# A change to a kernel

A Trainium2 kernel in raw Bass. Each change is traced through the code before it is run; then its result is given, and at the end why.

## The inputs

From the reference program:

~~~python
kernel_name = 'mk_xattn_seq_d4_seqx_r4_5f992f'
~~~

The reference program's inputs, by name, type and shape:

~~~text
x: float32 [16, 256, 256]
ctx_2048: float32 [16, 77, 512]
mask_S_fk1: float32 [256]
mask_S_fk0: float32 [256]
L0_xattn_wq: float32 [256, 256]
L0_xattn_wk: float32 [512, 64]
L0_xattn_wv: float32 [512, 64]
L0_xattn_wo: float32 [256, 256]
L0_xattn_norm_w: float32 [256]
L1_xattn_Wq: float32 [256, 1024]
L1_xattn_Wk: float32 [512, 1024]
L1_xattn_Wv: float32 [512, 1024]
L1_xattn_Wo: float32 [1024, 256]
L1_xattn_bo: float32 [256]
L1_xattn_token_indices_A: int32 [2]
L1_xattn_token_indices_B: int32 [2]
L2_xattn_Wq: float32 [256, 1024]
L2_xattn_Wk: float32 [512, 1024]
L2_xattn_Wv: float32 [512, 1024]
L2_xattn_Wo: float32 [1024, 256]
L2_xattn_bo: float32 [256]
L2_xattn_token_indices_A: int32 [2]
L2_xattn_token_indices_B: int32 [2]
L3_xattn_Wq: float32 [256, 1024]
L3_xattn_Wk: float32 [512, 1024]
L3_xattn_Wv: float32 [512, 1024]
L3_xattn_Wo: float32 [1024, 256]
L3_xattn_bo: float32 [256]
L3_xattn_token_indices_A: int32 [2]
L3_xattn_token_indices_B: int32 [2]
~~~

## The kernel

This version passes the check below.

~~~python
from contextlib import ExitStack
import concourse.bass as bass
from concourse import mybir
F32 = mybir.dt.float32
F32R = mybir.dt.float32r
I32 = mybir.dt.int32
ALU = mybir.AluOpType
ACT = mybir.ActivationFunctionType
AX = mybir.AxisListType
P = 128
LAYERS = 4
B, SQ, C = 16, 256, 256
SK, E = 77, 512
HEADS, HD = 16, 64
HD0, KVH0 = 16, 4
REP0 = HEADS // KVH0
CT, ET, QT = C // P, E // P, SQ // P
GB = 4
GROUPS = B // GB
GK, GQ = GB * SK, GB * SQ
HH = HEADS // 2
FLAT = HH * SK
HFLAT = FLAT // 2
FT = (FLAT + P - 1) // P
LAST = FLAT - (FT - 1) * P
HALVES = LAYERS * 2
UNITS = HALVES * GROUPS
ITEMS = GB * QT
MT = HEADS * HD // P
HMT = MT // 2
MATS = 2 * (LAYERS - 1)
N_G = HH * CT
N_U = GB * FT // 2
RCH = 512
EPS = 1e-5
SUPPRESS = 20.0
SCALE = HD ** -0.5
SCALE0 = HD0 ** -0.5
KV0_DMAS = KVH0 * 2 * REP0
def rows_of(t):
    return LAST if t == FT - 1 else P
def build(nc, xT, ctxT, wkv0, wkv, wheads, normw, bo, masks, tokens, outT):
    kv_dram = nc.dram_tensor("kv_dram", (UNITS, 2, P, HH * GK), F32, kind="Internal").ap()
    base_dram = nc.dram_tensor("base_dram", (UNITS, C, GQ), F32, kind="Internal").ap()
    query_dram = nc.dram_tensor("query_dram", (UNITS, C, GQ), F32, kind="Internal").ap()
    w_dram = nc.dram_tensor("w_dram", (HALVES, 2, HD, HH * C), F32, kind="Internal").ap()
    with ExitStack() as whole:
        def sb(name, shape, dt):
            return whole.enter_context(nc.sbuf_tensor(name, shape, dt))
        def sem(name):
            return whole.enter_context(nc.semaphore(name))
        ident = sb("ident", [P, P], F32)
        bo_sb = sb("bo_sb", [P, HALVES, CT], F32)
        key_is = sb("key_is", [4, LAYERS, GK], F32R)
        penalty = sb("penalty", [4, SQ], F32R)
        stored = [sem(f"stored{b}") for b in range(GB)]
        with ExitStack() as part:
            prepare(nc, part, xT, ctxT, wkv0, wkv, wheads, normw, bo, masks, tokens,
                    kv_dram, base_dram, query_dram, w_dram, ident, bo_sb, key_is, penalty, stored)
        with ExitStack() as part:
            attend(nc, part, kv_dram, base_dram, query_dram, w_dram,
                   ident, bo_sb, key_is, penalty, stored, outT)
def prepare(nc, ctx, xT, ctxT, wkv0, wkv, wheads, normw, bo, masks, tokens,
            kv_dram, base_dram, query_dram, w_dram, ident, bo_sb, key_is, penalty, stored):
    def sb(name, shape, dt):
        return ctx.enter_context(nc.sbuf_tensor(name, shape, dt))
    def sem(name):
        return ctx.enter_context(nc.semaphore(name))
    ctx_raw = sb("ctx_raw", [P, ET, B * SK], F32)
    ctx_hi = sb("ctx_hi", [P, ET, B * SK], F32R)
    ctx_lo = sb("ctx_lo", [P, ET, B * SK], F32R)
    w0_raw = sb("w0_raw", [P, ET, P], F32)
    w0_hi = sb("w0_hi", [P, ET, P], F32R)
    w0_lo = sb("w0_lo", [P, ET, P], F32R)
    w_raw = sb("w_raw", [P, ET, MT * P], F32)
    w_hi = [sb(f"w_hi{m}", [P, ET, MT * P], F32R) for m in range(2)]
    w_lo = [sb(f"w_lo{m}", [P, ET, MT * P], F32R) for m in range(2)]
    kv_hi = sb("kv_hi", [P, 2, HMT, GK], F32R)
    kv_lo = sb("kv_lo", [P, 2, HMT, GK], F32R)
    xr = sb("xr", [P, CT, RCH], F32)
    xsq = sb("xsq", [P, CT, RCH], F32)
    ms = sb("ms", [P, RCH], F32)
    root = sb("root", [P, RCH], F32)
    inv = sb("inv", [P, RCH], F32)
    corr = sb("corr", [P, RCH], F32)
    inv2 = sb("inv2", [P, RCH], F32)
    ones = sb("ones", [P, P], F32)
    kv_scale = sb("kv_scale", [P, 1], F32)
    nw = sb("nw", [P, CT], F32)
    nw2 = sb("nw2", [P, CT], F32)
    tok = sb("tok", [4, (LAYERS - 1) * 4], I32)
    tokf = sb("tokf", [4, (LAYERS - 1) * 4], F32)
    wrap = sb("wrap", [4, (LAYERS - 1) * 4], F32)
    keyno = sb("keyno", [4, SK], F32)
    rowno = sb("rowno", [4, 1], F32)
    sel = sb("sel", [4, 8], F32)
    is_a = sb("is_a", [4, SK], F32)
    is_b = sb("is_b", [4, SK], F32)
    other = sb("other", [4, SK], F32)
    mrow = sb("mrow", [4, SQ], F32)
    mhi = sb("mhi", [4, SQ], F32R)
    mlo = sb("mlo", [4, SQ], F32)
    ps = ctx.enter_context(nc.psum_tensor("proj_ps", [P, 8, 512], F32))
    small_in = sem("small_in")
    ctx_in = sem("ctx_in")
    w0_in = sem("w0_in")
    w_in = sem("w_in")
    w_copied = sem("w_copied")
    xr_in = sem("xr_in")
    xn_out = sem("xn_out")
    kv_out = [sem(f"kv_out{h}") for h in range(2)]
    consts = sem("consts")
    ctx_hi_done = sem("ctx_hi_done")
    ctx_lo_done = sem("ctx_lo_done")
    w0_hi_done = sem("w0_hi_done")
    w_hi_done = sem("w_hi_done")
    w_lo_done = sem("w_lo_done")
    squared = sem("squared")
    summed = sem("summed")
    ms_done = sem("ms_done")
    rooted = sem("rooted")
    xn_done = sem("xn_done")
    projected = sem("projected")
    kv_scaled = sem("kv_scaled")
    hi_done = sem("hi_done")
    lo_done = sem("lo_done")
    dve_step = sem("dve_step")
    x_v = xT.rearrange("(c p) q -> p c q", p=P)
    CPG = GQ // RCH
    block = ctx.enter_context(nc.Block())
    @block.gpsimd
    def _(pool):
        nc.gpsimd.memset(ones[:], 1.0).then_inc(consts, 1)
        nc.gpsimd.memset(ident[:], 0.0).then_inc(consts, 1)
        nc.gpsimd.iota(keyno[:], pattern=[[1, SK]], base=0, channel_multiplier=0,
                       allow_small_or_imprecise_dtypes=True).then_inc(consts, 1)
        nc.gpsimd.iota(rowno[:], pattern=[[0, 1]], base=0, channel_multiplier=1,
                       allow_small_or_imprecise_dtypes=True).then_inc(consts, 1)
        pool.wait_ge(consts, 4)
        nc.gpsimd.affine_select(out=ident[:], in_=ident[:], compare_op=ALU.not_equal, fill=1.0, base=0,
                                pattern=[[-1, P]], channel_multiplier=1).then_inc(consts, 1)
    @block.sync
    def _(sp):
        sp.dma_start(ctx_raw[:], ctxT.rearrange("(e p) k -> p e k", p=P)).then_inc(ctx_in, 16)
        sp.dma_start(w0_raw[:], wkv0.rearrange("(e p) n -> p e n", p=P)).then_inc(w0_in, 16)
        sp.dma_start(xr[:], x_v[:, :, 0:RCH]).then_inc(xr_in, 16)
        sp.dma_start(nw[:], normw).then_inc(small_in, 16)
        sp.dma_start(bo_sb[:].rearrange("p l c -> p (l c)"), bo).then_inc(small_in, 16)
        for r in range(4):
            sp.dma_start(mrow[r:r + 1, :], masks[r // 2:r // 2 + 1, :]).then_inc(small_in, 16)
            sp.dma_start(tok[r:r + 1, :], tokens).then_inc(small_in, 16)
        for g in range(GROUPS):
            for c in range(CT):
                sp.dma_start(base_dram[g, c * P:(c + 1) * P, :],
                             xT[c * P:(c + 1) * P, g * GQ:(g + 1) * GQ]).then_inc(stored[g], 16)
        sp.dma_start(w_dram, wheads).then_inc(w_copied, 16)
        sp.wait_ge(lo_done, GROUPS)
        for kv in range(2):
            for h in range(HEADS):
                for part, src in enumerate((kv_hi, kv_lo)):
                    r = kv * HD + (h // REP0) * HD0
                    u, s = (h // HH) * GROUPS, h % HH
                    sp.dma_start(
                        kv_dram[u:u + GROUPS, kv, part * HD:part * HD + HD0,
                                s * GK:(s + 1) * GK].rearrange("u p n -> p u n"),
                        src[r:r + HD0, 0, :, :].bitcast(F32)).then_inc(kv_out[kv], 16)
        def matrix(j, m, chunks):
            following = sp.snap((j + 1) % MATS)
            sp.wait_ge(w_lo_done, j + 1)
            sp.dma_start(w_raw[:], wkv[following].rearrange("(e p) n -> p e n", p=P)).then_inc(w_in, 16)
            with sp.Fori(0, GROUPS) as g:
                for half in range(2):
                    sp.wait_ge(lo_done, (j * GROUPS + g) * MT + (GROUPS + HMT * (half + 1)))
                    u = (j - m) * GROUPS + g + (2 + half) * GROUPS
                    for part, src in enumerate((kv_hi, kv_lo)):
                        for odd in range(2):
                            sp.dma_start(
                                kv_dram[u, m, part * HD:(part + 1) * HD, :].rearrange(
                                    "p (t s n) -> p t s n", t=HMT, s=2)[:, :, odd, :],
                                src[odd * HD:(odd + 1) * HD, half, :, :].bitcast(F32)
                            ).then_inc(kv_out[half], 16)
                if chunks:
                    n = m * GROUPS + g
                    nxt = sp.snap((n + 1) % (GROUPS * CPG))
                    group, place = sp.snap(n // CPG), sp.snap(n % CPG)
                    sp.wait_ge(xn_done, n + 1)
                    sp.dma_start(query_dram[group].rearrange("(c p) q -> p c q", p=P)[
                        :, :, bass.ds(place * RCH, RCH)], xr[:]).then_inc(xn_out, 16)
                    sp.wait_ge(xn_out, n * 16 + 16)
                    sp.dma_start(xr[:], x_v[:, :, bass.ds(nxt * RCH, RCH)]).then_inc(xr_in, 16)
        for m in range(2):
            matrix(m, m, True)
        with sp.Fori(1, LAYERS - 1) as l:
            for m in range(2):
                matrix(l * 2 + m, m, False)
        for half in range(2):
            sp.wait_ge(kv_out[half], 16 * (2 * HEADS + 4 * MATS * GROUPS))
        for g in range(GROUPS):
            sp.wait_ge(stored[g], 32)
        sp.wait_ge(xn_out, 16 * GROUPS * CPG)
        sp.wait_ge(xr_in, 16 * (GROUPS * CPG + 1))
        sp.wait_ge(w_copied, 16)
        sp.wait_ge(w_in, 16 * (MATS + 1))
    def matrices(eng, split, job):
        def matrix(j, m, chunks):
            for late in range(2):
                with eng.Fori(late * 2, late * 2 + 2) as g:
                    job(j, m, g, chunks)
                if not late:
                    split(j + 1, 1 - m)
        for m in range(2):
            matrix(m, m, True)
        with eng.Fori(1, LAYERS - 1) as l:
            for m in range(2):
                matrix(l * 2 + m, m, False)
    @block.scalar
    def _(act):
        def split(j, m):
            act.wait_ge(w_in, j * 16 + 16)
            for e in range(ET):
                last = nc.scalar.copy(w_hi[m][:, e, :], w_raw[:, e, :])
            last.then_inc(w_hi_done, 1)
        def job(j, m, g, chunks):
            n = j * GROUPS + g
            for mt in range(MT):
                if chunks and mt == 0:
                    act.wait_ge(xr_in, n * 16 + 16)
                    nc.scalar.activation(xsq[:], xr[:], ACT.Square).then_inc(squared, 1)
                if chunks and mt == 2:
                    act.wait_ge(ms_done, n + 1)
                    nc.scalar.activation(root[:], ms[:], ACT.Sqrt).then_inc(rooted, 1)
                act.wait_ge(projected, n * MT + (GROUPS + mt + 1))
                if mt % HMT == 0:
                    act.wait_ge(kv_out[mt // HMT], n * 64 + 16 * 2 * HEADS)
                dst, src = kv_hi[:, mt // HMT, mt % HMT, :], ps[:, mt % 4, 0:GK]
                if m == 0:
                    ins = nc.scalar.mul(dst, src, SCALE)
                else:
                    ins = nc.scalar.copy(dst, src)
                ins.then_inc(hi_done, 1)
        act.dma_start(w_raw[:], wkv[0].rearrange("(e p) n -> p e n", p=P)).then_inc(w_in, 16)
        act.wait_ge(w0_in, 16)
        nc.scalar.copy(w0_hi[:], w0_raw[:]).then_inc(w0_hi_done, 1)
        act.wait_ge(ctx_in, 16)
        for e in range(ET):
            nc.scalar.copy(ctx_hi[:, e, :], ctx_raw[:, e, :]).then_inc(ctx_hi_done, 1)
        split(0, 0)
        act.wait_ge(kv_scaled, 1)
        for g in range(GROUPS):
            act.wait_ge(projected, g + 1)
            nc.scalar.mul(kv_hi[:, 0, g, :], ps[:, g, 0:GK], kv_scale[:]).then_inc(hi_done, 1)
        for kv in range(2):
            act.wait_ge(kv_out[kv], 16 * 2 * HEADS)
        matrices(act, split, job)
    @block.vector
    def _(dve):
        steps = [0]
        def then_wait(ins):
            steps[0] += 1
            ins.then_inc(dve_step, 1)
            dve.wait_ge(dve_step, steps[0])
        def split(j, m):
            dve.wait_ge(w_hi_done, j + 1)
            nc.vector.tensor_tensor(w_lo[m][:], w_raw[:], w_hi[m][:].bitcast(F32),
                                    ALU.subtract).then_inc(w_lo_done, 1)
        def tile_lo(n, mt, m):
            dve.wait_ge(hi_done, n * MT + (GROUPS + mt + 1))
            dst, src = kv_lo[:, mt // HMT, mt % HMT, :], ps[:, mt % 4, 0:GK]
            hi = kv_hi[:, mt // HMT, mt % HMT, :].bitcast(F32)
            if m == 0:
                ins = nc.vector.scalar_tensor_tensor(dst, src, SCALE, hi, ALU.mult, ALU.subtract)
            else:
                ins = nc.vector.tensor_tensor(dst, src, hi, ALU.subtract)
            ins.then_inc(lo_done, 1)
        nc.vector.memset(kv_scale[0:HD, :], SCALE).then_inc(kv_scaled, 1)
        nc.vector.memset(kv_scale[HD:P, :], 1.0).then_inc(kv_scaled, 1)
        dve.wait_ge(w0_hi_done, 1)
        nc.vector.tensor_tensor(w0_lo[:], w0_raw[:], w0_hi[:].bitcast(F32), ALU.subtract)
        for e in range(ET):
            dve.wait_ge(ctx_hi_done, e + 1)
            nc.vector.tensor_tensor(ctx_lo[:, e, :], ctx_raw[:, e, :], ctx_hi[:, e, :].bitcast(F32),
                                    ALU.subtract).then_inc(ctx_lo_done, 1)
        split(0, 0)
        dve.wait_ge(kv_scaled, 2)
        for g in range(GROUPS):
            dve.wait_ge(hi_done, g + 1)
            nc.vector.scalar_tensor_tensor(kv_lo[:, 0, g, :], ps[:, g, 0:GK], kv_scale[:],
                                           kv_hi[:, 0, g, :].bitcast(F32),
                                           ALU.mult, ALU.subtract).then_inc(lo_done, 1)
        dve.wait_ge(small_in, 16 * 10)
        dve.wait_ge(consts, 5)
        then_wait(nc.vector.tensor_scalar(nw2[:], nw[:], SCALE0 / SCALE, None, ALU.mult))
        then_wait(nc.vector.tensor_scalar(sel[:, 0:1], rowno[:], 2.0, None, ALU.is_lt))
        then_wait(nc.vector.tensor_scalar(sel[:, 1:2], rowno[:], 2.0, None, ALU.is_ge))
        then_wait(nc.vector.tensor_scalar(sel[:, 4:5], rowno[:], 0.0, None, ALU.is_equal))
        then_wait(nc.vector.tensor_scalar(sel[:, 2:3], rowno[:], 2.0, sel[:, 4:5], ALU.is_equal, ALU.add))
        then_wait(nc.vector.tensor_scalar(sel[:, 3:4], sel[:, 2:3], -1.0, 1.0, ALU.mult, ALU.add))
        then_wait(nc.vector.tensor_scalar(mrow[:], mrow[:], -1.0, 1.0, ALU.mult, ALU.add))
        then_wait(nc.vector.tensor_scalar(mrow[:], mrow[:], -SUPPRESS, None, ALU.mult))
        then_wait(nc.vector.tensor_copy(mhi[:], mrow[:]))
        then_wait(nc.vector.tensor_tensor(mlo[:], mrow[:], mhi[:].bitcast(F32), ALU.subtract))
        then_wait(nc.vector.tensor_scalar(mlo[:], mlo[:], sel[:, 3:4], None, ALU.mult))
        then_wait(nc.vector.scalar_tensor_tensor(penalty[:], mhi[:].bitcast(F32), sel[:, 2:3], mlo[:],
                                                 ALU.mult, ALU.add))
        then_wait(nc.vector.tensor_copy(tokf[:], tok[:]))
        then_wait(nc.vector.tensor_scalar(wrap[:], tokf[:], 0.0, float(SK), ALU.is_lt, ALU.mult))
        then_wait(nc.vector.tensor_tensor(tokf[:], tokf[:], wrap[:], ALU.add))
        then_wait(nc.vector.memset(key_is[:, 0, :].bitcast(F32), 0.0))
        for l in range(1, LAYERS):
            k = (l - 1) * 4
            then_wait(nc.vector.tensor_scalar(is_a[:], keyno[:], tokf[:, k:k + 1], None, ALU.is_equal))
            then_wait(nc.vector.scalar_tensor_tensor(is_a[:], keyno[:], tokf[:, k + 1:k + 2], is_a[:],
                                                     ALU.is_equal, ALU.max))
            then_wait(nc.vector.tensor_scalar(is_b[:], keyno[:], tokf[:, k + 2:k + 3], None, ALU.is_equal))
            then_wait(nc.vector.scalar_tensor_tensor(is_b[:], keyno[:], tokf[:, k + 3:k + 4], is_b[:],
                                                     ALU.is_equal, ALU.max))
            then_wait(nc.vector.tensor_scalar(other[:], is_b[:], -1.0, 1.0, ALU.mult, ALU.add))
            then_wait(nc.vector.tensor_tensor(is_a[:], is_a[:], other[:], ALU.mult))
            then_wait(nc.vector.tensor_scalar(is_a[:], is_a[:], sel[:, 0:1], None, ALU.mult))
            then_wait(nc.vector.scalar_tensor_tensor(is_b[:], is_b[:], sel[:, 1:2], is_a[:], ALU.mult, ALU.add))
            for s in range(GB):
                then_wait(nc.vector.tensor_copy(key_is[:, l, s * SK:(s + 1) * SK], is_b[:]))
        before = steps[0]
        NS = 4
        def mean_square(n):
            dve.wait_ge(summed, n + 1)
            nc.vector.tensor_scalar(ms[:], ps[:, 4, 0:RCH], 1.0 / C, EPS, ALU.mult, ALU.add).then_inc(ms_done, 1)
        def norm(n):
            def step(s, ins):
                ins.then_inc(dve_step, 1)
                dve.wait_ge(dve_step, n * NS + (before + s))
            dve.wait_ge(rooted, n + 1)
            step(1, nc.vector.reciprocal(inv[:], root[:]))
            step(2, nc.vector.scalar_tensor_tensor(corr[:], inv[:], -0.5, inv[:], ALU.mult, ALU.mult))
            step(3, nc.vector.tensor_tensor(corr[:], corr[:], ms[:], ALU.mult))
            step(4, nc.vector.scalar_tensor_tensor(inv2[:], corr[:], 1.5, inv[:], ALU.add, ALU.mult))
            for c in range(CT):
                last = nc.vector.scalar_tensor_tensor(xr[:, c, :], xr[:, c, :], nw2[:, c:c + 1], inv2[:],
                                                      ALU.mult, ALU.mult)
            last.then_inc(xn_done, 1)
        def job(j, m, g, chunks):
            n = j * GROUPS + g
            for mt in range(MT):
                if chunks and mt == 1:
                    mean_square(n)
                if chunks and mt == 4:
                    norm(n)
                tile_lo(n, mt, m)
        for kv in range(2):
            dve.wait_ge(kv_out[kv], 16 * 2 * HEADS)
        matrices(dve, split, job)
    @block.tensor
    def _(pe):
        def project(out, hi, lo, cols, keys):
            passes = [(a, b) for a, b in ((hi, ctx_hi), (hi, ctx_lo), (lo, ctx_hi))]
            for e in range(ET):
                for n, (a, b) in enumerate(passes):
                    last = nc.tensor.matmul(out, a[:, e, cols], b[:, e, keys], start=(e == 0 and n == 0),
                                            stop=(e == ET - 1 and n == 2))
            return last
        def split(j, m):
            pass
        def job(j, m, g, chunks):
            n = j * GROUPS + g
            for mt in range(MT):
                if mt == 0:
                    pe.wait_ge(w_lo_done, j + 1)
                if chunks and mt == 1:
                    pe.wait_ge(squared, n + 1)
                    for c in range(CT):
                        last = nc.tensor.matmul(ps[:, 4, 0:RCH], ones[:], xsq[:, c, :], start=(c == 0),
                                                stop=(c == CT - 1))
                    last.then_inc(summed, 1)
                pe.wait_ge(lo_done, n * MT + mt + 1)
                project(ps[:, mt % 4, 0:GK], w_hi[m], w_lo[m], slice(mt * P, (mt + 1) * P),
                        bass.ds(g * GK, GK)).then_inc(projected, 1)
        pe.wait_ge(ctx_lo_done, ET)
        for g in range(GROUPS):
            project(ps[:, g, 0:GK], w0_hi, w0_lo, slice(0, P), slice(g * GK, (g + 1) * GK)).then_inc(projected, 1)
        pe.wait_ge(consts, 5)
        matrices(pe, split, job)
def attend(nc, ctx, kv_dram, base_dram, query_dram, w_dram, ident, bo_sb, key_is, penalty, stored, outT):
    def sb(name, shape, dt):
        return ctx.enter_context(nc.sbuf_tensor(name, shape, dt))
    def sem(name):
        return ctx.enter_context(nc.semaphore(name))
    wh_hi = [sb(f"wh_hi{m}", [P, HH, C], F32R) for m in range(2)]
    wh_lo = [sb(f"wh_lo{m}", [P, HH, C], F32R) for m in range(2)]
    kv = [sb(f"kv{m}", [P, HH, GK], F32R) for m in range(2)]
    g_hi = sb("g_hi", [P, CT, GB, FLAT], F32R)
    g_lo = sb("g_lo", [P, CT, GB, FLAT], F32R)
    uT = sb("uT", [P, CT, GB, FLAT], F32)
    u_hi = sb("u_hi", [P, GB, FT, C], F32R)
    u_lo = sb("u_lo", [P, GB, FT, C], F32R)
    xq = [sb(f"xq{k}", [P, CT, SQ], F32) for k in range(2)]
    x_hi = [sb(f"x_hi{k}", [P, CT, SQ], F32R) for k in range(2)]
    x_lo = [sb(f"x_lo{k}", [P, CT, SQ], F32R) for k in range(2)]
    probs = [sb(f"probs{k}", [P, FLAT], F32) for k in range(2)]
    pT_hi = sb("pT_hi", [P, FT, SQ], F32R)
    pT_lo = sb("pT_lo", [P, FT, SQ], F32R)
    base = [sb(f"base{k}", [P, CT, SQ], F32) for k in range(2)]
    res = [sb(f"res{k}", [P, CT, SQ], F32) for k in range(2)]
    neg_max = [sb(f"neg_max{k}", [P, HH], F32) for k in range(2)]
    total = [sb(f"total{k}", [P, HH], F32) for k in range(2)]
    recip = [sb(f"recip{k}", [P, HH], F32) for k in range(2)]
    idle = sb("idle", [P, 4], F32)
    scores = ctx.enter_context(nc.psum_tensor("scores", [P, 4, 512], F32))
    work = ctx.enter_context(nc.psum_tensor("work", [P, 4, 512], F32))
    kv_in = [sem(f"kv_in{m}") for m in range(2)]
    wh_in = [sem(f"wh_in{m}") for m in range(2)]
    wh_hi_done = [sem(f"wh_hi_done{m}") for m in range(2)]
    wh_split = [sem(f"wh_split{m}") for m in range(2)]
    xq_in = [sem(f"xq_in{k}") for k in range(2)]
    base_in = [sem(f"base_in{k}") for k in range(2)]
    x_hi_done = sem("x_hi_done")
    x_split = sem("x_split")
    g_made = sem("g_made")
    g_hi_done = sem("g_hi_done")
    g_lo_done = sem("g_lo_done")
    uT_made = sem("uT_made")
    uT_act = sem("uT_act")
    uT_dve = sem("uT_dve")
    u_made = sem("u_made")
    u_hi_done = sem("u_hi_done")
    u_lo_done = sem("u_lo_done")
    scored = sem("scored")
    maxed = sem("maxed")
    exped = sem("exped")
    totalled = sem("totalled")
    recips = sem("recips")
    normed = sem("normed")
    turned = sem("turned")
    pT_hi_done = sem("pT_hi_done")
    pT_lo_done = sem("pT_lo_done")
    attended = sem("attended")
    res_done = sem("res_done")
    zeroed = sem("zeroed")
    block = ctx.enter_context(nc.Block())
    LATE = UNITS - GROUPS
    LAST_UNIT = UNITS - 1
    VALUES_AFTER = (2, 4, 6)
    G_PARTS = (range(0, 6), range(6, 11), range(11, N_G))
    def g_at(j):
        h, c = j // CT, j % CT
        return (slice(None), c, slice(None), slice(h * SK, (h + 1) * SK))
    def u_pair(s):
        b, t = s % GB, s // GB * 2
        if t == FT - 1:
            bs = slice(2 * b, 2 * b + 2)
            return [(2 * b, t), (2 * b + 1, t)], LAST, (slice(0, LAST), bs, t, slice(None))
        return [(b, t), (b, t + 1)], P, (slice(None), b, slice(t, t + 2), slice(None))
    def bank(j):
        return (j + 2) % 4
    def by_batch(ap):
        return ap.rearrange("p (b k) -> p b k", b=GB)
    @block.sync
    def _(sp):
        def load_kv(v, m, rows):
            for part in range(2):
                sp.dma_start(kv[m][part * HD:part * HD + rows, :, :].bitcast(F32),
                             kv_dram[v, m, part * HD:part * HD + rows, :].rearrange(
                                 "p (h n) -> p h n", h=HH)).then_inc(kv_in[m], 16)
        def load_weights(lh, m):
            for part in range(2):
                sp.dma_start(wh_lo[m][part * HD:(part + 1) * HD, :, :].bitcast(F32),
                             w_dram[lh, m].rearrange("p (h n) -> p h n", h=HH)).then_inc(wh_in[m], 16)
        def cols(b):
            return slice(b * SQ, (b + 1) * SQ)
        def load_queries(src, b):
            sp.dma_start(xq[b % 2][:], query_dram[src].rearrange("(c p) q -> p c q", p=P)[:, :, cols(b)]
                         ).then_inc(xq_in[b % 2], 16)
        base_rows = base_dram.rearrange("u c q -> (u c) q")
        def load_base(first_row, b):
            sp.dma_start(base[b % 2][:], base_rows[bass.ds(first_row, C), :].rearrange("(c p) q -> p c q", p=P)[:, :, cols(b)]
                         ).then_inc(base_in[b % 2], 16)
        def store(u, b, late):
            sp.wait_ge(res_done, u * GB + (b + 3))
            if late is None:
                for dst in (base_dram, query_dram):
                    sp.dma_start(dst[u + GROUPS].rearrange("(c p) q -> p c q", p=P)[:, :, cols(b)],
                                 res[b % 2][:]).then_inc(stored[b], 16)
            else:
                for c in range(CT):
                    sp.dma_start(outT[c * P:(c + 1) * P, bass.ds(late * GQ + b * SQ, SQ)],
                                 res[b % 2][:, c, :]).then_inc(stored[b], 16)
        def unit(u, src, next_src, next_rows, weights=None, late=None):
            stored_before = sp.snap(u * 32 + 32)
            base_row = sp.snap(u * C)
            if next_rows:
                sp.wait_ge(g_made, u * N_G + N_G)
                load_kv(u + 1, 0, next_rows)
            if weights is not None:
                load_weights(weights, 0)
            for b in range(2, GB):
                sp.wait_ge(x_split, u * GB + (b - 1))
                sp.wait_ge(stored[b], stored_before)
                load_queries(src, b)
            if next_rows:
                sp.wait_ge(uT_made, u * N_G + N_G)
                load_kv(u + 1, 1, next_rows)
            if weights is not None:
                load_weights(weights, 1)
            for b in range(2):
                sp.wait_ge(res_done, u * GB + (b + 1))
                sp.wait_ge(stored[b], stored_before)
                load_base(base_row, b)
            for b in range(2):
                if next_rows:
                    sp.wait_ge(x_split, u * GB + (b + 3))
                    sp.wait_ge(stored[b], stored_before)
                    load_queries(next_src, b)
                store(u, b, late)
                load_base(base_row, b + 2)
            for b in range(2, GB):
                store(u, b, late)
        sp.wait_ge(zeroed, 2)
        load_kv(0, 0, HD0)
        load_weights(0, 0)
        load_queries(0, 0)
        load_queries(0, 1)
        load_kv(0, 1, HD0)
        load_weights(0, 1)
        def layer(l, rows, next_rows, last=False):
            first, G3 = l * (2 * GROUPS), GROUPS - 1
            with sp.Fori(0, G3) as g:
                unit(first + g, first + g, first + (g + 1), rows)
            unit(first + G3, first + G3, first, rows, weights=l * 2 + 1)
            second = first + GROUPS
            with sp.Fori(0, G3) as g:
                unit(second + g, first + g, first + (g + 1), rows, late=g if last else None)
            if last:
                unit(second + G3, first + G3, None, 0, late=G3)
            else:
                unit(second + G3, first + G3, first + 2 * GROUPS, next_rows, weights=l * 2 + 2)
        layer(0, HD0, HD)
        with sp.Fori(1, LAYERS - 1) as l:
            layer(l, HD, HD)
        layer(LAYERS - 1, HD, 0, last=True)
        for b in range(GB):
            sp.wait_ge(stored[b], (UNITS + 1) * 32)
    def in_turn(eng, unit):
        with eng.Fori(0, HALVES - 1) as lh:
            with eng.Fori(0, GROUPS - 1) as g:
                unit(lh * GROUPS + g, lh, False)
            unit(lh * GROUPS + (GROUPS - 1), lh, True)
        with eng.Fori(0, GROUPS - 1) as g:
            unit(g + LATE, HALVES - 1, False)
        unit(LAST_UNIT, HALVES - 1, False)
    @block.scalar
    def _(act):
        def weights_hi(lh, m):
            act.wait_ge(wh_in[m], lh * 32 + 32)
            nc.scalar.copy(wh_hi[m][:], wh_lo[m][:].bitcast(F32)).then_inc(wh_hi_done[m], 1)
        def queries_hi(v, b):
            k = b % 2
            act.wait_ge(xq_in[k], v * 32 + 16 * (b // 2 + 1))
            if v is not FIRST or b > 1:
                act.wait_ge(scored, v * ITEMS + 2 * (b - 1))
            nc.scalar.copy(x_hi[k][:], xq[k][:]).then_inc(x_hi_done, 1)
        def tiles_hi(v, js):
            for j in js:
                act.wait_ge(g_made, v * N_G + (j + 1))
                nc.scalar.copy(g_hi[g_at(j)], by_batch(scores[:, j % 4, 0:GK])).then_inc(g_hi_done, 1)
        def tiles_uT(u, js):
            for j in js:
                act.wait_ge(uT_made, u * N_G + (j + 1))
                nc.scalar.copy(uT[g_at(j)], by_batch(work[:, bank(j), 0:GK])).then_inc(uT_act, 1)
        def exponents(u, i):
            act.wait_ge(maxed, u * ITEMS + (i + 1))
            act.wait_ge(turned, u * ITEMS + (i + 1))
            k = i % 2
            for h in range(HH):
                last = nc.scalar.activation(
                    probs[k][:, h * SK:(h + 1) * SK],
                    scores[:, 2 * k + h // 4, (h % 4) * SK:(h % 4 + 1) * SK],
                    ACT.Exp, bias=neg_max[k][:, h:h + 1])
            last.then_inc(exped, 1)
        def turned_hi(u, i):
            act.wait_ge(turned, u * ITEMS + (i + 3))
            q = slice(i % QT * P, (i % QT + 1) * P)
            nc.scalar.copy(pT_hi[:, 0:FT - 1, q], work[:, 0, :].rearrange("p (t q) -> p t q", q=P))
            nc.scalar.copy(pT_hi[0:LAST, FT - 1, q], work[0:LAST, 1, 0:P]).then_inc(pT_hi_done, 1)
        def unit(u, lh, weights):
            exponents(u, 0)
            tiles_uT(u, range(0, N_G // 2, 2))
            exponents(u, 1)
            queries_hi(u, 2)
            tiles_uT(u, range(N_G // 2, N_G, 2))
            for s in range(N_U):
                _, r, at = u_pair(s)
                act.wait_ge(u_made, u * N_U + (s + 1))
                nc.scalar.copy(u_hi[at], work[0:r, bank(s), :].rearrange("p (a n) -> p a n", a=2)).then_inc(u_hi_done, 1)
            for i in range(ITEMS):
                if i in VALUES_AFTER:
                    if i + 2 < ITEMS:
                        exponents(u, i + 2)
                    if i == 2:
                        queries_hi(u, 3)
                    elif u is not LAST_UNIT:
                        queries_hi(u + 1, i // 2 - 2)
                    if weights and i in (2, 4):
                        weights_hi(lh + 1, i // 2 - 1)
                    if i == 6 and u is not LAST_UNIT:
                        tiles_hi(u + 1, G_PARTS[0])
                    turned_hi(u, i)
                else:
                    if i == ITEMS - 1 and u is not LAST_UNIT:
                        tiles_hi(u + 1, G_PARTS[1])
                    turned_hi(u, i)
                    if i + 2 < ITEMS:
                        exponents(u, i + 2)
            if u is not LAST_UNIT:
                tiles_hi(u + 1, G_PARTS[2])
        act.wait_ge(zeroed, 3)
        nc.scalar.activation(idle[:, 3:4], idle[:, 2:3], ACT.Exp).then_inc(exped, 2)
        FIRST = 0
        weights_hi(0, 0)
        for b in range(2):
            queries_hi(FIRST, b)
        tiles_hi(0, range(N_G))
        weights_hi(0, 1)
        in_turn(act, unit)
    @block.vector
    def _(dve):
        def tiles_lo(v, js):
            for j in js:
                dve.wait_ge(g_hi_done, v * N_G + (j + 1))
                nc.vector.tensor_tensor(g_lo[g_at(j)], by_batch(scores[:, j % 4, 0:GK]),
                                        g_hi[g_at(j)].bitcast(F32), ALU.subtract).then_inc(g_lo_done, 1)
        def tiles_uT(u, js):
            for j in js:
                dve.wait_ge(uT_made, u * N_G + (j + 1))
                nc.vector.tensor_copy(uT[g_at(j)], by_batch(work[:, bank(j), 0:GK])).then_inc(uT_dve, 1)
        def maxima(u, i):
            k = i % 2
            dve.wait_ge(scored, u * ITEMS + (i + 1))
            nc.vector.tensor_reduce(neg_max[k][:].rearrange("p (a h) -> p a h", a=2),
                                    scores[:, 2 * k:2 * k + 2, 0:HFLAT].rearrange("p a (h n) -> p a h n", n=SK),
                                    AX.X, ALU.max, negate=True).then_inc(maxed, 1)
        def totals(u, i):
            k = i % 2
            dve.wait_ge(exped, u * ITEMS + (i + 3))
            nc.vector.tensor_reduce(total[k][:], probs[k][:].rearrange("p (h n) -> p h n", n=SK),
                                    AX.X, ALU.add).then_inc(totalled, 1)
            dve.wait_ge(totalled, u * ITEMS + (i + 1))
            nc.vector.reciprocal(recip[k][:], total[k][:]).then_inc(recips, 1)
        def turned_lo(u, i):
            dve.wait_ge(pT_hi_done, u * ITEMS + (i + 1))
            q = slice(i % QT * P, (i % QT + 1) * P)
            nc.vector.tensor_tensor(pT_lo[:, 0:FT - 1, q], work[:, 0, :].rearrange("p (t q) -> p t q", q=P),
                                    pT_hi[:, 0:FT - 1, q].bitcast(F32), ALU.subtract)
            nc.vector.tensor_tensor(pT_lo[0:LAST, FT - 1, q], work[0:LAST, 1, 0:P],
                                    pT_hi[0:LAST, FT - 1, q].bitcast(F32), ALU.subtract).then_inc(pT_lo_done, 1)
        def result(u, lh, b):
            k = b % 2
            dve.wait_ge(attended, u * GB + (b + 1))
            dve.wait_ge(base_in[k], u * 32 + 16 * (b // 2 + 1))
            dve.wait_ge(stored[(b + 2) % GB], u * 32 + 32 * (1 + b // 2))
            for c in range(CT):
                last = nc.vector.scalar_tensor_tensor(
                    res[k][:, c, :], work[:, 2 + k, c * SQ:(c + 1) * SQ], bo_sb[:, lh, c:c + 1],
                    base[k][:, c, :], ALU.add, ALU.add)
            last.then_inc(res_done, 1)
        def split_lo(lh, m):
            dve.wait_ge(wh_hi_done[m], lh + 1)
            nc.vector.tensor_tensor(wh_lo[m][:], wh_lo[m][:].bitcast(F32), wh_hi[m][:].bitcast(F32),
                                    ALU.subtract).then_inc(wh_split[m], 1)
        def unit(u, lh, weights):
            maxima(u, 0)
            maxima(u, 1)
            tiles_uT(u, range(1, N_G // 2, 2))
            totals(u, 0)
            maxima(u, 2)
            tiles_uT(u, range(N_G // 2 + 1, N_G, 2))
            totals(u, 1)
            for s in range(N_U):
                _, r, at = u_pair(s)
                dve.wait_ge(u_hi_done, u * N_U + (s + 1))
                nc.vector.tensor_tensor(u_lo[at], work[0:r, bank(s), :].rearrange("p (a n) -> p a n", a=2),
                                        u_hi[at].bitcast(F32), ALU.subtract).then_inc(u_lo_done, 1)
            for i in range(ITEMS):
                if 0 < i and i + 2 < ITEMS:
                    maxima(u, i + 2)
                if i == 1:
                    totals(u, 2)
                if i in VALUES_AFTER:
                    totals(u, i + 1)
                    if i + 2 < ITEMS:
                        totals(u, i + 2)
                    if i == 6 and u is not LAST_UNIT:
                        tiles_lo(u + 1, G_PARTS[0])
                    result(u, lh, i // 2 - 1)
                if i == ITEMS - 1 and u is not LAST_UNIT:
                    tiles_lo(u + 1, G_PARTS[1])
                turned_lo(u, i)
                if weights and i in (3, 5):
                    split_lo(lh + 1, i // 2 - 1)
            if u is not LAST_UNIT:
                tiles_lo(u + 1, G_PARTS[2])
            result(u, lh, GB - 1)
        for m in range(2):
            nc.vector.memset(kv[m][:].bitcast(F32), 0.0).then_inc(zeroed, 1)
        nc.vector.memset(idle[:, 0:1], 0.0).then_inc(pT_lo_done, 1)
        nc.vector.memset(idle[:, 1:2], 0.0).then_inc(res_done, 2)
        nc.vector.memset(idle[:, 2:3], 0.0).then_inc(zeroed, 1)
        split_lo(0, 0)
        tiles_lo(0, range(N_G))
        split_lo(0, 1)
        in_turn(dve, unit)
    @block.gpsimd
    def _(pool):
        def queries_lo(v, b):
            k = b % 2
            pool.wait_ge(x_hi_done, v * GB + (b + 1))
            nc.gpsimd.tensor_tensor(x_lo[k][:], xq[k][:], x_hi[k][:].bitcast(F32), ALU.subtract).then_inc(x_split, 1)
        def unit(u):
            for i in range(ITEMS):
                k = i % 2
                pool.wait_ge(recips, u * ITEMS + (i + 1))
                p3 = probs[k][:].rearrange("p (h n) -> p h n", n=SK)
                nc.gpsimd.tensor_tensor(p3, p3, recip[k][:].unsqueeze(2).to_broadcast((P, HH, SK)),
                                        ALU.mult).then_inc(normed, 1)
                if i in (0, 3):
                    queries_lo(u, i // 2 + 2)
                if i in (5, 7) and u is not LAST_UNIT:
                    queries_lo(u + 1, i // 2 - 2)
        for b in range(2):
            queries_lo(0, b)
        with pool.Fori(0, LAST_UNIT) as u:
            unit(u)
        unit(LAST_UNIT)
    @block.tensor
    def _(pe):
        def products(out, m, h, c):
            for n, w in enumerate((wh_hi, wh_lo)):
                last = nc.tensor.matmul(out, w[m][:, h, c * P:(c + 1) * P], kv[m][:, h, :],
                                        start=(n == 0), stop=(n == 1))
            return last
        def make_g(v, lh, js):
            for j in js:
                if j == 0:
                    pe.wait_ge(kv_in[0], v * 32 + 32)
                    pe.wait_ge(wh_split[0], lh + 1)
                if v is not FIRST and j in (0, 2):
                    pe.wait_ge(exped, v * ITEMS + (1 + j // 2))
                if j >= 4:
                    pe.wait_ge(g_lo_done, v * N_G + (j - 3))
                products(scores[:, j % 4, 0:GK], 0, j // CT, j % CT).then_inc(g_made, 1)
        def make_uT(u, lh, js):
            for j in js:
                if j == 0:
                    pe.wait_ge(kv_in[1], u * 32 + 32)
                    pe.wait_ge(wh_split[1], lh + 1)
                    pe.wait_ge(res_done, u * GB + 1)
                if j == 1:
                    pe.wait_ge(res_done, u * GB + 2)
                if j == 2:
                    pe.wait_ge(pT_lo_done, u * ITEMS + 1)
                if j >= 4:
                    pe.wait_ge(uT_dve if j % 2 else uT_act, u * (N_G // 2) + (j - 4) // 2 + 1)
                products(work[:, bank(j), 0:GK], 1, j // CT, j % CT).then_inc(uT_made, 1)
        def make_u(u):
            for s in range(N_U):
                tiles, r, _ = u_pair(s)
                if s < 4:
                    pe.wait_ge(uT_dve if s % 2 else uT_act, u * (N_G // 2) + (N_G - 4 + s) // 2 + 1)
                else:
                    pe.wait_ge(u_lo_done, u * N_U + (s - 3))
                for k, (b, t) in enumerate(tiles):
                    for c in range(CT):
                        last = nc.tensor.transpose(work[0:r, bank(s), (k * CT + c) * P:(k * CT + c + 1) * P],
                                                   uT[:, c, b, t * P:t * P + r], ident[:])
                last.then_inc(u_made, 1)
        def score(u, lh, i):
            b, q, k = i // QT, slice(i % QT * P, (i % QT + 1) * P), i % 2
            if i == 0:
                pe.wait_ge(g_lo_done, u * N_G + N_G)
            pe.wait_ge(x_split, u * GB + (b + 1))
            pe.wait_ge(exped, u * ITEMS + (i + 1))
            x = (x_hi[b % 2], x_lo[b % 2])
            out = [scores[:, 2 * k + a, 0:HFLAT] for a in range(2)]
            for c in range(CT):
                for n, (xp, gp) in enumerate(((x[0], g_hi), (x[0], g_lo), (x[1], g_hi))):
                    for a in range(2):
                        nc.tensor.matmul(out[a], xp[:, c, q], gp[:, c, b, a * HFLAT:(a + 1) * HFLAT],
                                         start=(c == 0 and n == 0), stop=False)
            for a in range(2):
                last = nc.tensor.matmul(out[a], penalty[:, q], key_is[:, lh // 2, :], start=False, stop=True)
            last.then_inc(scored, 1)
        def turn(u, i):
            if i == 0:
                pe.wait_ge(u_lo_done, u * N_U + (N_U - 2))
            pe.wait_ge(normed, u * ITEMS + (i + 1))
            pe.wait_ge(pT_lo_done, u * ITEMS + (i + 1))
            for t in range(FT):
                n = rows_of(t)
                out = work[:, 0, t * P:(t + 1) * P] if t < FT - 1 else work[0:n, 1, 0:P]
                last = nc.tensor.transpose(out, probs[i % 2][:, t * P:t * P + n], ident[:])
            last.then_inc(turned, 1)
        def attend_values(u, b):
            if b == 0:
                pe.wait_ge(u_lo_done, u * N_U + N_U)
            pe.wait_ge(pT_lo_done, u * ITEMS + (2 * b + 3))
            pe.wait_ge(res_done, u * GB + (b + 1))
            for c in range(CT):
                for t in range(FT):
                    r = rows_of(t)
                    for n, (up, pp) in enumerate(((u_hi, pT_hi), (u_hi, pT_lo), (u_lo, pT_hi))):
                        last = nc.tensor.matmul(work[:, 2 + b % 2, c * SQ:(c + 1) * SQ],
                                                up[0:r, b, t, c * P:(c + 1) * P], pp[0:r, t, :],
                                                start=(t == 0 and n == 0), stop=(t == FT - 1 and n == 2))
            last.then_inc(attended, 1)
        def unit(u, lh, weights):
            score(u, lh, 0)
            score(u, lh, 1)
            make_uT(u, lh, range(N_G // 2))
            score(u, lh, 2)
            make_uT(u, lh, range(N_G // 2, N_G))
            make_u(u)
            nxt = lh + 1 if weights else lh
            for i in range(ITEMS):
                if 0 < i and i + 2 < ITEMS:
                    score(u, lh, i + 2)
                if i + 2 >= ITEMS and u is not LAST_UNIT:
                    make_g(u + 1, nxt, G_PARTS[i + 2 - ITEMS])
                if i in VALUES_AFTER:
                    attend_values(u, i // 2 - 1)
                turn(u, i)
            if u is not LAST_UNIT:
                make_g(u + 1, nxt, G_PARTS[2])
            attend_values(u, GB - 1)
        nc.tensor.transpose(work[:, 0, 0:P], ident[:], ident[:]).then_inc(turned, 2)
        FIRST = 0
        make_g(FIRST, 0, range(N_G))
        in_turn(pe, unit)
def kernel(**inputs):
    import numpy as np
    import concourse.bacc as bacc
    from concourse.bass_utils import run_bass_kernel_spmd
    a = {k: np.asarray(v) for k, v in inputs.items()}
    L = [f"L{l}_xattn_" for l in range(LAYERS)]
    def heads_first(w, d):
        out = np.zeros((2, HD, HH, C), np.float32)
        out[:, :d] = w.reshape(2, HH, d, C).transpose(0, 2, 1, 3)
        return out.reshape(2, HD, HH * C)
    wheads = np.zeros((HALVES, 2, HD, HH * C), np.float32)
    bo = np.zeros((P, HALVES, CT), np.float32)
    for l in range(LAYERS):
        q, o, d = ("wq", "wo", HD0) if l == 0 else ("Wq", "Wo", HD)
        wheads[2 * l:2 * l + 2, 0] = heads_first(a[L[l] + q].T, d)
        wheads[2 * l:2 * l + 2, 1] = heads_first(a[L[l] + o], d)
        if l:
            bo[:, 2 * l, :] = a[L[l] + "bo"].reshape(CT, P).T
    arrays = {
        "xT": a["x"].reshape(B * SQ, C).T,
        "ctxT": a["ctx_2048"].reshape(B * SK, E).T,
        "wkv0": np.concatenate([a[L[0] + "wk"], a[L[0] + "wv"]], axis=1),
        "wkv": np.stack([a[L[l] + w] for l in range(1, LAYERS) for w in ("Wk", "Wv")]),
        "wheads": wheads,
        "normw": a[L[0] + "norm_w"].reshape(CT, P).T,
        "bo": bo.reshape(P, HALVES * CT),
        "masks": np.stack([a["mask_S_fk1"], a["mask_S_fk0"]]),
        "tokens": np.concatenate([a[L[l] + f"token_indices_{s}"] for l in range(1, LAYERS) for s in "AB"])[None, :],
    }
    arrays = {k: np.ascontiguousarray(v) for k, v in arrays.items()}
    nc = bacc.Bacc("TRN2", target_bir_lowering=False, num_devices=1)
    aps = {k: nc.dram_tensor(k, v.shape, mybir.dt.from_np(v.dtype), kind="ExternalInput").ap()
           for k, v in arrays.items()}
    outT = nc.dram_tensor("outT", (C, B * SQ), F32, kind="ExternalOutput").ap()
    build(nc, outT=outT, **aps)
    r = run_bass_kernel_spmd(nc, [arrays], core_ids=[0])
    return np.ascontiguousarray(r.results[0]["outT"].T).reshape(B, SQ, C)
~~~

## The check

Each version is built for the chip and then run in the instruction-level simulator with its race detector on. The run must end, and the outputs must be finite and agree with the reference within bounds. A version can fail by a data race, a semaphore race, a deadlock, NaN or inf, wrong values, a read of memory that it has not written, or a refusal by the build. The simulator fills memory that was never written with NaN and refuses most reads of bytes that still belong to an earlier tile. The race detector takes semaphore waits and drains, with what follows from them, as order. Queue order serves between TensorE's matmuls and transposes, except in the row-tile case below; on another engine it does not order a compute instruction's write after an earlier compute instruction's read, whatever the distance. It also counts as data races, when nothing orders them, two engines on one PSUM bank and 32-partition quadrant, reads included; two matmuls from different row tiles of one tiling mode into one bank and quadrant; and two Pool instructions in which different Q7 cores both read or both write the same 16 partitions, the cores being counted from each operand's start partition. A wait on an engine's compute instruction covers its earlier compute instructions. Most reads of SBUF or PSUM bytes last written under another tensor's name are refused, padding included.

## Change 1, to the kernel above

~~~diff
--- before.py
+++ after.py
@@ -395,7 +395,7 @@
     xq = [sb(f"xq{k}", [P, CT, SQ], F32) for k in range(2)]
     x_hi = [sb(f"x_hi{k}", [P, CT, SQ], F32R) for k in range(2)]
     x_lo = [sb(f"x_lo{k}", [P, CT, SQ], F32R) for k in range(2)]
-    probs = [sb(f"probs{k}", [P, FLAT], F32) for k in range(2)]
+    probs = [sb(f"probs{k}", [P, FLAT], F32) for k in range(3)]
     pT_hi = sb("pT_hi", [P, FT, SQ], F32R)
     pT_lo = sb("pT_lo", [P, FT, SQ], F32R)
     base = [sb(f"base{k}", [P, CT, SQ], F32) for k in range(2)]
@@ -439,7 +439,7 @@
     LATE = UNITS - GROUPS
     LAST_UNIT = UNITS - 1
     VALUES_AFTER = (2, 4, 6)
-    G_PARTS = (range(0, 6), range(6, 11), range(11, N_G))
+    G_PARTS = (range(0, 2), range(2, 9), range(9, N_G))
     def g_at(j):
         h, c = j // CT, j % CT
         return (slice(None), c, slice(None), slice(h * SK, (h + 1) * SK))
@@ -486,15 +486,15 @@
         def unit(u, src, next_src, next_rows, weights=None, late=None):
             stored_before = sp.snap(u * 32 + 32)
             base_row = sp.snap(u * C)
+            for b in range(2, GB):
+                sp.wait_ge(x_split, u * GB + (b - 1))
+                sp.wait_ge(stored[b], stored_before)
+                load_queries(src, b)
             if next_rows:
                 sp.wait_ge(g_made, u * N_G + N_G)
                 load_kv(u + 1, 0, next_rows)
             if weights is not None:
                 load_weights(weights, 0)
-            for b in range(2, GB):
-                sp.wait_ge(x_split, u * GB + (b - 1))
-                sp.wait_ge(stored[b], stored_before)
-                load_queries(src, b)
             if next_rows:
                 sp.wait_ge(uT_made, u * N_G + N_G)
                 load_kv(u + 1, 1, next_rows)
@@ -567,11 +567,12 @@
                 nc.scalar.copy(uT[g_at(j)], by_batch(work[:, bank(j), 0:GK])).then_inc(uT_act, 1)
         def exponents(u, i):
             act.wait_ge(maxed, u * ITEMS + (i + 1))
-            act.wait_ge(turned, u * ITEMS + (i + 1))
+            if i != 2:
+                act.wait_ge(turned, u * ITEMS + (i + 1 if i < 2 else i))
             k = i % 2
             for h in range(HH):
                 last = nc.scalar.activation(
-                    probs[k][:, h * SK:(h + 1) * SK],
+                    probs[i % 3][:, h * SK:(h + 1) * SK],
                     scores[:, 2 * k + h // 4, (h % 4) * SK:(h % 4 + 1) * SK],
                     ACT.Exp, bias=neg_max[k][:, h:h + 1])
             last.then_inc(exped, 1)
@@ -640,7 +641,7 @@
         def totals(u, i):
             k = i % 2
             dve.wait_ge(exped, u * ITEMS + (i + 3))
-            nc.vector.tensor_reduce(total[k][:], probs[k][:].rearrange("p (h n) -> p h n", n=SK),
+            nc.vector.tensor_reduce(total[k][:], probs[i % 3][:].rearrange("p (h n) -> p h n", n=SK),
                                     AX.X, ALU.add).then_inc(totalled, 1)
             dve.wait_ge(totalled, u * ITEMS + (i + 1))
             nc.vector.reciprocal(recip[k][:], total[k][:]).then_inc(recips, 1)
@@ -717,7 +718,7 @@
             for i in range(ITEMS):
                 k = i % 2
                 pool.wait_ge(recips, u * ITEMS + (i + 1))
-                p3 = probs[k][:].rearrange("p (h n) -> p h n", n=SK)
+                p3 = probs[i % 3][:].rearrange("p (h n) -> p h n", n=SK)
                 nc.gpsimd.tensor_tensor(p3, p3, recip[k][:].unsqueeze(2).to_broadcast((P, HH, SK)),
                                         ALU.mult).then_inc(normed, 1)
                 if i in (0, 3):
@@ -795,7 +796,7 @@
             for t in range(FT):
                 n = rows_of(t)
                 out = work[:, 0, t * P:(t + 1) * P] if t < FT - 1 else work[0:n, 1, 0:P]
-                last = nc.tensor.transpose(out, probs[i % 2][:, t * P:t * P + n], ident[:])
+                last = nc.tensor.transpose(out, probs[i % 3][:, t * P:t * P + n], ident[:])
             last.then_inc(turned, 1)
         def attend_values(u, b):
             if b == 0:
~~~

### Trace

1. The hunks in order:
 - `probs` goes from 2 to 3 buffers of [P, 616] F32.
 - `G_PARTS` becomes 0..1, 2..8, 9..15, which touches scores banks, `g_made`, `g_hi_done` and `g_lo_done`.
 - In SP `unit`, the loads of query blocks 2 and 3 move ahead of `load_kv(u + 1, 0, ...)` and `load_weights(weights, 0)`. This touches `xq`, `kv[0]` and `wh_lo[0]`.
 - In `exponents`, the wait on `turned` is weakened for i >= 3 and dropped for i = 2. The write moves to `probs[i % 3]`.
 - In `totals`, the read moves to `probs[i % 3]`. `total[k]` and `recip[k]` keep k = i % 2.
 - The Pool product and the PE `turn` move to `probs[i % 3]`. Pool still reads `recip[k]` with k = i % 2.

2. Space in `attend`, in bytes per partition:
 - whole-kernel tensors: 512 + 64 + 4928 + 1024 = 6528
 - `wh_hi` and `wh_lo`: 32768
 - `kv`: 19712
 - `g_hi`, `g_lo`, `uT`: 59136
 - `u_hi`, `u_lo`: 40960
 - `xq`, `x_hi`, `x_lo`: 12288
 - `probs`: 7392
 - `pT_hi`, `pT_lo`: 10240
 - `base`, `res`: 8192
 - small tensors: 208

 The total is 197424. The Trainium skill's SBUF page gives about 208 KiB usable, or 212992, so it fits. The third buffer is fully written before any read, since 8 heads of 77 columns make all 616.

3. Is `probs` itself still protected? `turned` starts at 2, so turn(u,i) brings it to 8u + i + 3. The slots for i = 0..7 are 0,1,2,0,1,2,0,1.
 - i=0 reuses slot 0 from item 6 of u-1. That needs 8u+1, and the wait is 8u+1.
 - i=1 needs item 7, so 8u+2, and waits for 8u+2.
 - i=2 needs item 5 of u-1, so 8u. The earlier ACT wait for 8u+2 in exponents(u,1) covers it.
 - i=3 needs turn(u,0), so 8u+3, and waits for 3 past 8u. Items 4..7 need turn(1)..turn(4), so 4..7 past 8u, and wait for exactly those.

 PE `turn` waits on `normed`, Pool waits on `recips`, and the DVE reduction precedes the reciprocal. All readers and writers of the old slot are therefore covered, and `probs` closes.

4. Does the new `G_PARTS` deadlock?
 - At PE i=6, j=0 waits `exped` >= 8(u+1)+1, which is exp 6 (2+7 = 9 past 8u). ACT issued that exponent at i=4.
 - At i=7, j=2 waits for exp 7, issued at ACT i=5.
 - In part 1, j=4..8 wait for `g_lo_done` 1..5. ACT does `tiles_hi` 2..8 before `turned_hi(7)`, and DVE does `tiles_lo` 2..8 before `turned_lo(7)`.
 - Before that, both engines need turn(6), which PE issued ahead of part 1.
 - In part 2, j=9 waits for 6 and j=15 for 12, and these follow turn(7) on PE. Each tile's consumer comes in the same relative place, so no cycle forms.
 - Bank reuse follows `j % 4` with `g_lo_done` j-3. Banks 0 and 1 are released by exp 6, and banks 2 and 3 by exp 7.

5. Does the SP move break anything?
 - `load_queries(src, 2)` waits `x_split` >= 4u+1, and block 3 waits for 4u+2. Pool reaches these in the previous unit at i=5 and i=7, or in its initial pair for u=0.
 - Neither needs the kv load of u+1. `stored[b]` at 32u+32 belongs to the previous unit, whose stores are already issued.
 - The rewrite of `kv[0]` and `wh_lo[0]` still follows `sp.wait_ge(g_made, u * N_G + N_G)`. Per-slot order on `xq_in` is unchanged. This closes.

6. What else did the old `turned` wait hold? `neg_max[k]` is rewritten by maxima(i) after `scored` i+1, and score(i) waits for the exponent of item i-2, so it closes. `total[0]` is rewritten at totals(4) after reciprocal(2) read it. The DVE wait on `totalled` for item 3 names an instruction after reciprocal(2) and covers it, so it closes.

7. Is `recip[k]` still protected? DVE writes it with `nc.vector.reciprocal(recip[k][:], total[k][:])`. Pool reads it through `recip[k][:].unsqueeze(2)` in the product of item i and then increments `normed`. Two recip slots remain, so reciprocal(i) must follow Pool's product of item i-2.
 - totals(2) runs at DVE i=1, after `turned_lo(u,0)`. That waited on `pT_hi_done`, hence turn(0), hence `normed` for item 0. Ordered.
 - totals(3) runs at i=2, after `turned_lo(u,1)`. Ordered.
 - totals(4) also runs at i=2, directly after totals(3), while `turned_lo(u,2)` comes at the end of that trip. The remaining route is `dve.wait_ge(exped, u * ITEMS + (i + 3))`, the exponent of item 4.

8. Following that route with u=0: ACT at i=2 calls exponents(4) before `turned_hi(u, 2)`. Its `turned` wait is now >= 4, which is turn(1). The old wait was >= 5, which was turn(2) and implied `normed` for item 2.
 - Its `maxed` >= 5 wait leads to score(4). PE issues that at its i=2, before turn(2).
 - score(4) waits `exped` >= 5 (exponent 2) and `x_split` >= 3. Pool reaches 3 with `queries_lo(u, 2)` at Pool i=0, before the product of item 2.
 - totals(3) needs exponent 3, which waits for `turned` >= 3.

 None of these waits follows Pool's product of item 2.

9. Could DVE order itself after Pool some other way? `result(u, lh, 0)` is traced after totals(4). No DVE wait names `normed` or `x_split`. Pool's product of item 2 needs only `recips` >= 3, from totals(2). Reciprocal(4) on DVE writes `recip[0]` while that product may still read `recip[0]`, and nothing orders the two.

10. The remaining items:
 - totals(5) at i=4 follows `turned_lo(3)` and is ordered.
 - totals(6) at i=4 precedes `turned_lo(4)`. Exponent 6 waits only for turn(3), so the same hole stands on `recip[0]` against the product of item 4.
 - totals(7) follows `turned_lo(5)`.
 - totals(0) and totals(1) follow the previous unit's `turned_lo(7)`.

11. Weighing: space, `probs` reuse, the g parts and the SP order all close. One fault remains, an unordered write after read on `recip[0]` between DVE and Pool. It is met first in unit 0 at totals(4) and recurs at totals(6). The missing order is structural, so the race detector should report it whatever the timing. Values might well come out right, but the forecast is a data race.

Verdict before the run: it fails with a data race (chance of passing: 4 in 100).

### Result

The version failed with a data race.

~~~text
RaceCondition: Single-core race (core 0)
WRITE(recip0) without proper synchronization with prior op READ(recip0) which is Pool instruction #16, but this WRITE is only synchronized with Pool instructions through #15.
Prior Instruction I-6586 :  PL TensorTensor wait:S[recips]>=R[Pool_tmp_6583] out=[dt.float32@probs2_set:[[616, 128], [1, 616]]] in=[dt.float32@probs2_set:[[616, 128], [1, 616]], dt.float32@recip0_set:[[8, 128], [1, 8], [0, 77]]] op=AluOpType.mult  update:S[normed]++1
Current Instruction I-5680 : DVE Reciprocal wait:S[totalled]>=R[DVE_tmp_5658] out=[dt.float32@recip0_set:[[8, 128], [1, 8]]] in=[dt.float32@total0_set:[[8, 128], [1, 8]]]  update:S[recips]++1
~~~

## Trying a fix

Steps 7 to 9 found it: Pool I-6586 on `probs2` and `recip0` is item 2's product, and DVE I-5680 writes `recip0`, at totals(4) by step 8. A third `recip` slot makes item i-3 the reader; a `normed` wait would restore the dropped order.

~~~diff
--- before.py
+++ after.py
@@ -403,5 +403,5 @@
     neg_max = [sb(f"neg_max{k}", [P, HH], F32) for k in range(2)]
     total = [sb(f"total{k}", [P, HH], F32) for k in range(2)]
-    recip = [sb(f"recip{k}", [P, HH], F32) for k in range(2)]
+    recip = [sb(f"recip{k}", [P, HH], F32) for k in range(3)]
     idle = sb("idle", [P, 4], F32)
     scores = ctx.enter_context(nc.psum_tensor("scores", [P, 4, 512], F32))
@@ -645,5 +645,5 @@
                                     AX.X, ALU.add).then_inc(totalled, 1)
             dve.wait_ge(totalled, u * ITEMS + (i + 1))
-            nc.vector.reciprocal(recip[k][:], total[k][:]).then_inc(recips, 1)
+            nc.vector.reciprocal(recip[i % 3][:], total[k][:]).then_inc(recips, 1)
         def turned_lo(u, i):
             dve.wait_ge(pT_hi_done, u * ITEMS + (i + 1))
@@ -720,5 +720,5 @@
                 pool.wait_ge(recips, u * ITEMS + (i + 1))
                 p3 = probs[i % 3][:].rearrange("p (h n) -> p h n", n=SK)
-                nc.gpsimd.tensor_tensor(p3, p3, recip[k][:].unsqueeze(2).to_broadcast((P, HH, SK)),
+                nc.gpsimd.tensor_tensor(p3, p3, recip[i % 3][:].unsqueeze(2).to_broadcast((P, HH, SK)),
                                         ALU.mult).then_inc(normed, 1)
                 if i in (0, 3):
~~~

Reciprocals 3 and 4 now need products 0 and 1, covered by `turned_lo(u, 1)`; 5 and 6 need 2 and 3, covered by `turned_lo(u, 3)`; 7 needs 4, covered by `turned_lo(u, 5)`. Items 0 to 2 follow the previous unit's `turned_lo(u, 7)`. The slot adds 32 bytes per partition, giving 197456. The remaining risk is a second fault hidden behind the first, in the SP order or the g parts; none was found. Chance of passing: 90 in 100.

The patched version passed the check.

The pass confirms that three `recip` slots in DVE and Pool remove the reported race, and that none hid behind it in the simulator; the patched version was not run on a chip. The patch cures the fault: it adds no wait, keeps the whole change, and gives up 32 bytes per partition. A `normed` wait before the reciprocal in `totals` is another place to mend; it was not tried.

## Why change 1 failed

The deciding rule is the check's: a write on one engine after another engine's read needs a chain of waits, and queue order on either engine does not supply it. Before the change, the exponent's `turned` wait guarded `recip` as well as `probs`.

A chip has the same hazard: the Trainium skill's overview says that engines synchronize only through semaphores, so Pool may scale item 2 by item 4's reciprocal.

The trace in hindsight. Steps 7 and 8 decided it, and they hold. The hole that step 10 adds, totals(6) against the product of item 4, was not reported by itself; the patched version closes it too, since item 6 then writes `recip[0]`, last read by item 3, which `turned_lo(u, 3)` orders. The patched version keeps the change's `probs` slots, `G_PARTS` and SP order, so its pass bears out the verdicts of steps 2 to 5 in the simulator. What step 5 says of `stored[b]` does not fit unit 0, where the count of 32 comes from the copies in `prepare`; its verdict does not depend on this.

To carry over. When a change weakens or drops a semaphore wait, list every other buffer that the old wait also protected, here the two-slot `recip` read by Pool, and check that each still has a chain of waits from its last reader to its next writer.
